# A change to a kernel

A Trainium2 kernel in raw Bass. Each change is traced through the code before it is run; then its result is given, and at the end why.

## The inputs

From the reference program:

~~~python
kernel_name = 'mk_adaln_d2_jaxref_r8_f7acf5'
~~~

The reference program's inputs, by name, type and shape:

~~~text
L0_attn_x: float32 [2, 1024, 256]
L0_attn_Wq: float32 [256, 256]
L0_attn_bq: float32 [256]
L0_attn_Wk: float32 [256, 256]
L0_attn_bk: float32 [256]
L0_attn_Wv: float32 [256, 256]
L0_attn_bv: float32 [256]
L0_ffn_gate_w: float32 [64, 256]
L0_ffn_gu_w: float32 [64, 128, 256]
L0_ffn_dp_w: float32 [64, 256, 64]
L0_ffn_sh_gate_w: float32 [64, 256]
L0_ffn_sh_up_w: float32 [64, 256]
L0_ffn_sh_down_w: float32 [256, 64]
L0_ffn_sh_gate1_w: float32 [1, 256]
L0_c: float32 [2, 256]
L0_wmod: float32 [256, 1536]
L1_attn_W_query: float32 [256, 256]
L1_attn_W_key: float32 [256, 256]
L1_attn_W_value: float32 [256, 256]
L1_attn_W_out: float32 [256, 256]
L1_attn_b_out: float32 [256]
L1_ffn_W_q: float32 [256, 128]
L1_ffn_keys: float32 [2, 64, 64]
L1_ffn_down_embed: float32 [512, 256]
L1_ffn_up_embed: float32 [512, 256]
L1_ffn_gate_w: float32 [256, 1024]
L1_ffn_up_w: float32 [256, 1024]
L1_ffn_down_w: float32 [1024, 256]
L1_c: float32 [2, 256]
L1_wmod: float32 [256, 1536]
~~~

## The kernel

This version passes the check below. Parts that the changes do not touch are left out, as marked.

~~~python
from contextlib import ExitStack
import concourse.bass as bass
from concourse import mybir
F32 = mybir.dt.float32
F32R = mybir.dt.float32r
BF16 = mybir.dt.bfloat16
U32 = mybir.dt.uint32
ALU = mybir.AluOpType
ACT = mybir.ActivationFunctionType
AX = mybir.AxisListType
P = 128
BATCH, SEQ, D = 2, 1024, 256
T = BATCH * SEQ
NT = T // P
TB = SEQ // P
# ... lines 16 to 22 left out
HEADS, HD = 16, 16
# ... lines 24 to 28 left out
HQ = 4
# ... lines 30 to 44 left out
def build(nc, a):
# ... lines 46 to 56 left out
    with ctx:
# ... lines 58 to 493 left out
        with ExitStack() as st:
# ... lines 495 to 905 left out
            def front_vector(dve, at):
# ... lines 907 to 940 left out
                if at == 0:
                    step = b_link(dve)
                    for t in range(NT + 1):
# ... lines 944 to 961 left out
                        if t in (6, 12, 14):
                            statistics((6, 12, 14).index(t))
                        if t in (7, 13, 15):
                            ln_rows(dve, (7, 13, 15).index(t), s_ln, 1)
# ... lines 966 to 1015 left out
        NU = BATCH * HEADS
        NV = NU // HQ
        KR = 6 * HD
        KM = KR + 3
# ... lines 1020 to 1022 left out
        def store_last(engine, half, heads=range(HQ)):
            v, b, cols = NV - 1, BATCH - 1, slice(half * GW, (half + 1) * GW)
            for h in heads:
                u = (v * HQ + h) % HEADS
                at = slice((u % TB) * HD, (u % TB + 1) * HD)
                for dst, r in ((cxt, 32 * h), (zb, 32 * h + HD)):
                    engine.dma_start(dst[at, u // TB, b * SEQ + half * GW:b * SEQ + (half + 1) * GW].bitcast(F32),
                                 cx[r:r + HD, v % 2, cols]).then_inc(s_last[half], 16)
# ... lines 1031 to 1039 left out
        with ExitStack() as vst:
            vs = sb(vst, "v_ones", [P, NU, TB, 2 * HD])
# ... lines 1042 to 1044 left out
            ks = [qk[:, 1, 0:HQ, :], qk[:, 1, HQ:, :], qk_t[:, 1]]
# ... lines 1046 to 1052 left out
            def load_qk(sp, v):
                slot = v % 3
                rows = qk_dram.rearrange("w n (u d) t -> w n d u t", d=HD)
                for r, n in ((0, 3), (3, 2), (5, 1)):
                    for i in range(n):
                        at = slice(r + i, KR, 6)
                        sp.dma_start(qs[slot][at, :, :],
                                     rows[0, i, :, v * HQ:(v + 1) * HQ, :]).then_inc(qk_in[slot], 16)
                        sp.dma_start(ks[slot][at, :, :],
                                     rows[1, 3 - n, :, v * HQ:(v + 1) * HQ, :]).then_inc(qk_in[slot], 16)
            rest = rzb0[:, :, :].rearrange("p k (r n) -> p (k r) n", n=GW)
            s_ln, s_lnt, s_h, s_proj, s_vp, s_p1, s_rest, s_p2, s_p3, s_v, s_ones = [sem(f"e_{n}") for n in
# ... lines 1065 to 1070 left out
            v_tile = lambda t: vs[:, (t // TB) * HEADS:(t // TB + 1) * HEADS, t % TB, 0:HD]
            v_bank = lambda t: ps[:, 6 + (t % 4) // 2 if t < NT // BATCH else 2 + (t % TB) // 2,
                                  (t % 2) * D:(t % 2 + 1) * D].rearrange("p (h d) -> p h d", h=HEADS)
            with ExitStack() as st:
                tiles = [(0, j) for j in range(4)] + [(1, j) for j in range(8)]
                NTI = len(tiles)
                STEPS = NTI * HQ
# ... lines 1078 to 1086 left out
                place = {e: n for n, e in enumerate(entries)}
                ahead = place[0, HQ * TB] + 1 + EARLY
                due = [min(len(entries), ahead + (at * 3 + min(h, 2) + 1) * (HQ * TB + 1) // (3 * NTI)
                           + min(LEAD, at * LEAD // NTI)) for at in range(NV * NTI) for h in range(HQ)]
                p_pre = xn[:, :, :].rearrange("p (r a) d -> p r (a d)", a=2)
                p_post = rzb0[:, :, :].rearrange("p k (r n) -> p (k r) n", n=GW)
                diagonal = [n for n, (g, j) in enumerate(tiles) if j >= 4 * g]
                def p_tiles(at):
                    n = (at % 3) * HQ
                    return p_pre[:, n:n + HQ, :] if n < 8 else p_post
                def p_tile(at, h):
                    n = (at % 3) * HQ + h
                    return p_pre[:, n, :] if n < 8 else p_post[:, n - 8, :]
                hmax = sb(st, "hmax", [P, 2, HQ * TB])
                hrest = sb(st, "hrest", [P, HQ * TB])
                masked = sb(st, "masked", [P, 2, SEQ])
                s_si, s_mx, s_dch, s_mp, s_rows, s_st, s_exp, s_av, s_cx, s_fill, s_msk = [sem(f"f_{n}") for n in
                    ("s", "mx", "dve", "mp", "rows", "st", "exp", "av", "cx", "fill", "msk")]
                s_cst = [sem("f_cst0"), sem("f_cst1")]
                s_bank = [0, 6]
                ST, AV = 2, 5
                VP = NT // BATCH // 2
                def product_at(at):
                    n = at - 2 - 2 * VP
                    return (8 + n // 2, n % 2) if 0 <= n < 16 else None
                def remainder_at(at):
                    n = at - 6 - 2 * VP
                    return 8 + n // 2 if 0 <= n < 16 and n % 2 == 0 else None
                def width(n):
                    g, j = tiles[n]
                    return (4 * g + 4 - max(4 * g, j)) * P
                with nc.Block() as block:
                    @block.sync
                    def _(sp):
                        def rows(v):
                            slot = v % 3
                            sp.wait_ge(s_mx, place[v, HQ * TB] + 1)
                            sp.dma_start(qs[slot][KR:KM, :, :].rearrange("p h (i q) -> p (h i) q", q=P),
                                         mrow[:, :]).then_inc(s_rows, 16)
                        def store(v):
                            b = v // (NV // BATCH)
                            sp.wait_ge(s_cx, 2 * (v + 1))
                            for h in range(HQ):
                                u = (v * HQ + h) % HEADS
                                at = slice((u % TB) * HD, (u % TB + 1) * HD)
                                k = u // TB
                                for dst, r in ((cxt, 32 * h), (zb, 32 * h + HD)):
                                    sp.dma_start(dst[at, k, b * SEQ:(b + 1) * SEQ].bitcast(F32),
                                                 cx[r:r + HD, v % 2, :]).then_inc(s_cst[v % 2], 16)
                        for j in range(NJ):
                            g, w, m = projected(j)
                            b, col = g // GB, (g % GB) * GW
                            if j == 4:
                                for i in range(4):
                                    sp.wait_ge(s_sts[i], 16)
                                load_qk(sp, 0)
                            if j == 8:
                                load_qk(sp, 1)
                            sp.wait_ge(s_p3, j + 1)
                            sp.dma_start(qk_dram[w, :, b * D + m * P:b * D + (m + 1) * P, col:col + GW]
                                         .rearrange("n p c -> p n c"), parts[:, j % 4]).then_inc(s_sts[j % 4], 16)
                        sp.wait_ge(s_proj, NJ)
                        rows(0)
                        for i in range(4):
                            sp.wait_ge(s_sts[i], 16 * 2)
                        load_qk(sp, 2)
                        sp.dma_start(wo[:, :, :], a["wo1"].rearrange("(k p) n -> p k n", p=P)).then_inc(s_wo, 16)
                        sp.dma_start(bo[:, :], a["bo1"]).then_inc(s_wo, 16)
                        for v in range(NV):
                            if v and v + 2 < NV:
                                if v + 2 == NV // BATCH:
                                    for i in range(4):
                                        sp.wait_ge(s_sts[i], 16 * NG)
                                sp.wait_ge(s_st, v * STEPS)
                                load_qk(sp, v + 2)
                            if v:
                                store(v - 1)
                            if v + 1 < NV:
                                rows(v + 1)
                        sp.wait_ge(s_cx, 2 * NV - 1)
# ... lines 1167 to 1177 stand in the diff
                            if j >= 4:
# ... lines 1179 to 1188 stand in the diff
                                pool.wait_ge(s_exp, (at + 1) * HQ)
                                here = p_tiles(at)[:, :, 0:P]
# ... lines 1191 to 1196 stand in the diff
                            at = place[v, n]
                            bank = s_bank[at % 2]
                            if at == 0:
                                pe.wait_ge(s_h, NG - 1)
                                pe.wait_ge(s_v, NT // BATCH)
                            if at >= 2:
                                pe.wait_ge(s_mx, at - 1)
                            if n == HQ * TB:
                                pe.wait_ge(s_mp, v + 1)
                                nc.tensor.transpose(ps[0:3 * HQ * TB, bank, 0:64].bitcast(BF16), mparts[:, :],
                                                    ident_b).then_inc(s_si, 1)
                                return
                            if n == 0:
                                pe.wait_ge(qk_in[v % 3], 12 * 16 * (v // 3 + 1))
                            h, i = divmod(n, TB)
                            k = (i + 1) * P
                            for lo in range(0, k, GW):
                                wd = min(GW, k - lo)
                                out = ps[:, bank + lo // GW, 0:wd]
                                last = nc.tensor.matmul(out, qs[v % 3][0:KR, h, i * P:(i + 1) * P],
                                                        ks[v % 3][0:KR, h, lo:lo + wd], start=True, stop=True)
                            last.then_inc(s_si, 1)
                        def st_tile(v, n, h):
                            g, j = tiles[n]
                            q0 = max(4 * g, j)
                            wd = width(n)
                            s = (v * NTI + n) * HQ + h
                            if n == 0 and h == 0:
# ... lines 1225 to 1233 stand in the diff
                            last = nc.tensor.matmul(out, ks[v % 3][0:KM, h, j * P:(j + 1) * P],
                                                    qs[v % 3][0:KM, h, q0 * P:q0 * P + wd], start=True, stop=True)
                            last.then_inc(s_st, 1)
                        def av_tiles(at):
                            v, n = divmod(at, NTI)
                            g, j = tiles[n]
                            off = (max(4 * g, j) - 4 * g) * P
                            if j == 0 and at:
                                pe.wait_ge(s_cx, 2 * v + g)
                            if n in diagonal:
                                pe.wait_ge(s_msk, v * len(diagonal) + diagonal.index(n) + 1)
                            else:
                                pe.wait_ge(s_exp, (at + 1) * HQ)
                            for h in range(HQ):
                                last = nc.tensor.matmul(ps[32 * h:32 * h + 32, AV, off:GW], vs[:, v * HQ + h, j, :],
                                                        p_tile(at, h)[:, 0:GW - off],
                                                        start=j == 0, stop=j == 4 * g + 3)
                            last.then_inc(s_av, 1)
                        def transposed(g):
                            if g >= GB:
                                pe.wait_ge(s_ln, g - GB + 1)
                            if g >= 2:
                                pe.wait_ge(s_h, g - 1)
                            ln_transposes(g, 0).then_inc(s_lnt, 1)
                        def product(j, k):
                            g, w, m = projected(j)
                            if k == 0 and g and j % 2 == 0:
                                pe.wait_ge(s_h, g)
                            if k == 0 and 8 <= j < 12:
                                pe.wait_ge(s_v, NT // BATCH + 2 * (j - 8) + 2)
                            elif k == 0 and j >= 4:
                                pe.wait_ge(s_rest, j - 3)
                            ins = nc.tensor.matmul(ps[:, 2 + j % 4, :], wqkv1[:, w, k, m * P:(m + 1) * P],
                                                   h_t[:, k, g * GW:(g + 1) * GW], start=k == 0, stop=k == KC - 1)
                            if k == KC - 1:
                                ins.then_inc(s_proj, 1)
                        def valued_late(p, i):
                            t = NT // BATCH + 2 * p + i
                            if i == 0:
                                pe.wait_ge(s_rest, p + 5)
                            for k in range(KC):
                                last = nc.tensor.matmul(ps[:, 2 + p, i * D:(i + 1) * D], h_t[:, k, t * P:(t + 1) * P],
                                                        wqkv1[:, 2, k, :], start=k == 0, stop=k == KC - 1)
                            if i == 1:
                                last.then_inc(s_vp, 1)
                        def valued(g):
                            if g:
                                pe.wait_ge(s_h, g)
                            for m in range(2):
                                if g:
                                    pe.wait_ge(s_v, 4 * (g - 1) + 2 * m + 2)
                                for i in range(2):
                                    t = 4 * g + 2 * m + i
                                    for k in range(KC):
                                        last = nc.tensor.matmul(ps[:, 6 + m, i * D:(i + 1) * D],
                                                                h_t[:, k, t * P:(t + 1) * P], wqkv1[:, 2, k, :],
                                                                start=k == 0, stop=k == KC - 1)
                                last.then_inc(s_vp, 1)
                        for g in range(GB):
                            transposed(g + 1)
                            for j in range(4 * g, 4 * g + 4):
                                for k in range(KC):
                                    product(j, k)
                        transposed(NG - 1)
                        for g in range(GB):
                            valued(g)
                        done = ahead
                        for n, e in enumerate(entries[0:ahead]):
                            max_item(*e)
                            if 2 <= n < 2 + 2 * VP:
                                valued_late((n - 2) // 2, n % 2)
                            if product_at(n):
                                product(*product_at(n))
                        for at in range(NV * NTI):
                            v, n = divmod(at, NTI)
                            for h in range(HQ):
                                st_tile(v, n, h)
                                for e in entries[done:due[at * HQ + h]]:
                                    max_item(*e)
                                done = max(done, due[at * HQ + h])
# ... lines 1314 to 1318 left out
                    def _(act):
# ... lines 1320 to 1354 left out
                        act.wait_ge(s_p3, NJ)
                        for at in range(NV * NTI):
# ... lines 1357 to 1364 left out
                            for h in range(HQ):
                                s = at * HQ + h
                                act.wait_ge(s_st, s + 1)
                                nc.scalar.activation(p_tile(at, h)[:, 0:w], ps[:, ST + s % 3, 0:w], ACT.Exp,
                                                     scale=HD ** -0.5).then_inc(s_exp, 1)
                        context(NV - 1, 1)
                    @block.vector
                    def _(dve):
# ... lines 1373 to 1403 left out
                        def remainder(j):
                            dve.wait_ge(s_p1, j + 1)
                            if j >= 4:
                                dve.wait_ge(s_p3, j - 3)
# ... lines 1408 to 1424 left out
                        dve.wait_ge(s_st, (NV - 2) * STEPS)
# ... lines 1426 to 2080 left out
~~~

## The check

Each version is built for the chip and then run in the instruction-level simulator with its race detector on. The run must end, and the outputs must be finite and agree with the reference within bounds. A version can fail by a data race, a semaphore race, a deadlock, NaN or inf, wrong values, a read of memory that it has not written, or a refusal by the build. The simulator fills memory that was never written with NaN and refuses most reads of bytes that still belong to an earlier tile.

## Change 1, to the kernel above

~~~diff
--- before.py
+++ after.py
@@ -1167,11 +1167,6 @@
                         store_last(sp, 0)
                     @block.gpsimd
                     def _(pool):
-                        nc.gpsimd.memset(vs[:, :, :, HD:], 1.0).then_inc(s_ones, 1)
-                        for s in range(2):
-                            pool.wait_ge(s_ones, s + 1)
-                            nc.gpsimd.memset(ks[s][KR:KM, :, :], 1.0).then_inc(s_ones, 1)
-                        pool.wait_ge(s_ones, 3)
                         ln_pool(pool, 2, range(GB, NG))
                         for j in range(NJ):
                             pool.wait_ge(s_p2, j + 1)
@@ -1179,10 +1174,12 @@
                                 pool.wait_ge(s_sts[j % 4], 16 * (j // 4))
                             nc.gpsimd.tensor_tensor(part3[:, j % 4, :], rest[:, j % 4, :], part2[:, j % 4, :],
                                                     ALU.subtract).then_inc(s_p3, 1)
+                            if j == 7:
+                                nc.gpsimd.memset(vs[:, :, :, HD:], 1.0).then_inc(s_ones, 1)
+                            if j == 11:
+                                nc.gpsimd.memset(ks[0][KR:KM, :, :], 1.0).then_inc(s_ones, 1)
                         pool.wait_ge(s_proj, NJ)
                         pool.wait_ge(s_p3, NJ)
-                        nc.gpsimd.memset(ks[2][KR:KM, :, :], 1.0).then_inc(s_fill, 1)
-                        pool.wait_ge(s_fill, 1)
                         for v in range(NV):
                             for n in diagonal:
                                 at = v * NTI + n
@@ -1191,6 +1188,9 @@
                                 nc.gpsimd.affine_select(here, here, pattern=[[0, HQ], [1, P]], base=0,
                                                         channel_multiplier=-1, compare_op=ALU.is_ge,
                                                         fill=0.0).then_inc(s_msk, 1)
+                                if v == 0 and n in diagonal[2:4]:
+                                    other = 1 + diagonal[2:4].index(n)
+                                    nc.gpsimd.memset(ks[other][KR:KM, :, :], 1.0).then_inc(s_fill, 1)
                     @block.tensor
                     def _(pe):
                         def max_item(v, n):
@@ -1225,9 +1225,9 @@
                                 pe.wait_ge(s_rows, 16 * (v + 1))
                             if s == 0:
                                 pe.wait_ge(s_rest, NJ)
-                                pe.wait_ge(s_ones, 3)
-                            if s == 2 * STEPS:
-                                pe.wait_ge(s_fill, 1)
+                                pe.wait_ge(s_ones, 2)
+                            if s in (STEPS, 2 * STEPS):
+                                pe.wait_ge(s_fill, s // STEPS)
                             if s >= 3:
                                 pe.wait_ge(s_exp, s - 2)
                             out = ps[:, ST + s % 3, 0:wd]
~~~

### Trace

**Step 1. The hunks.**
- Hunk 1 removes from the head of the Pool block the memsets of `vs[:, :, :, HD:]`, `ks[0][KR:KM]` and `ks[1][KR:KM]`, and the Pool waits on `s_ones` for 1, 2 and 3.
- Hunk 2a issues the `vs` memset after the `j == 7` subtract and the `ks[0]` memset after the `j == 11` subtract. Each adds 1 to `s_ones`.
- Hunk 2b removes the `ks[2]` memset and `pool.wait_ge(s_fill, 1)` ahead of the mask loop.
- Hunk 3 issues the memsets of `ks[1]` and `ks[2]` inside the mask loop at `v == 0`, each adding 1 to `s_fill`.
- Hunk 4 makes TensorE wait for `s_ones >= 2` at `s == 0` and for `s_fill >= s // STEPS` at `STEPS` and `2 * STEPS`.

**Step 2. Constants.** NU = 32, NV = 8, KR = 96, KM = 99, NTI = 12, STEPS = 48. With `tiles` of four `(0, j)` and eight `(1, j)`, `diagonal` = [0, 1, 2, 3, 8, 9, 10, 11], and `diagonal[2:4]` = [2, 3]. So `other` is 1 at n = 2 and 2 at n = 3. `product_at` runs j from 8 to 15, so NJ = 16 and both `j == 7` and `j == 11` occur. The four memsets have the same operands as before (SBUF, start partition 96 for `ks`), which Pool may write.

**Step 3. Counts.** `s_ones` receives two increments and the one printed wait asks for 2. Could different increments meet it? The value 2 needs both, so the wait is exact. `s_fill` receives two increments; TensorE waits for 1 at s = 48 and for 2 at s = 96. The wait for 2 needs both. The wait for 1 is the question of step 4.

**Step 4. Which memset meets `s_fill >= 1`?** Pool's stream at v = 0 is: wait `s_exp >= 12`, select n = 2, memset `ks[1]` (+1), wait `s_exp >= 16`, select n = 3, memset `ks[2]` (+1). No Pool wait on `s_fill` lies between the two memsets. The Trainium skill, "GPSIMD Engine Reference", warns that consecutive Pool instructions are no barrier between Q7 cores, since each core starts its share of the next instruction once it has finished its share of the present one. It also says an instruction completes when all eight cores are done. Each core therefore finishes its share of the `ks[1]` memset before it begins later instructions, and both memsets write partitions 96 to 98, which one core serves. The `ks[2]` memset cannot complete ahead of the `ks[1]` memset on that reading, so the value 1 belongs to `ks[1]`. The same shape already stands in `s_msk` and `s_p3`, which Pool increments repeatedly while other engines wait for intermediate values, but the closing argument is the per-core order.

**Step 5. Readers of the ones rows.** `st_tile` reads `ks[v % 3][0:KM]`.
- v = 0 reads `ks[0]` from s = 0, behind `pe.wait_ge(s_ones, 2)`.
- v = 1 reads `ks[1]` from s = 48, behind `s_fill >= 1`.
- v = 2 reads `ks[2]` from s = 96, behind `s_fill >= 2`.
- v = 3 to 7 reuse the slots later in TensorE's stream, after those waits.

`max_item` reads only `[0:KR]`, and `load_qk` writes `slice(r + i, KR, 6)`, below partition 96. Neither touches rows 96 to 98. The DVE wait `s_st >= (NV - 2) * STEPS` comes far after all four memsets are consumed.

**Step 6. Readers of the `vs` ones.** `av_tiles` reads `vs[:, v * HQ + h, j, :]` after `s_msk` or `s_exp`, which follow the first `st_tile` and hence `s_ones >= 2`. The value half is written through `v_tile`, columns `0:HD`, while the memset writes columns `HD:`. Both may now be in flight together on different engines, on disjoint bytes: each block of 32 elements splits into 16 and 16. The lines that write `v_tile` are left out; disjointness carries this access.

**Step 7. Deadlock.** Does TensorE's wait at s = 0 depend on anything after it? The `ks[0]` memset follows `pool.wait_ge(s_p2, 12)` and `s_sts[3] >= 32`. TensorE already waits for `s_rest >= NJ` at s = 0, and `remainder(15)` waits `s_p3 >= 12`, the `j == 11` subtract. The memset is the next Pool instruction with no wait in front, so it follows freely. The `s_fill` increments need `s_exp >= 12` and `>= 16`, that is `s_st` up to 16, all issued before s = 48. `act.wait_ge(s_p3, NJ)` depends on the j loop only, and the memsets add no waits to it. No cycle forms.

**Step 8. Earlier users of the memset bytes.** `vs` is freshly allocated; `ks[0]` and `ks[1]` are views of `qk`, `ks[2]` of `qk_t`. The first three memsets move later, so whatever ordered them after earlier users at the head of the block still does. The `ks[2]` memset formerly stood behind `s_proj >= NJ` and `s_p3 >= NJ`, which suggests that `qk_t` aliases storage used by the projection; both waits remain and precede the mask loop. Could a later memset overwrite something placed there meanwhile? The definitions of `qk`, `qk_t` and `parts` are left out. In the printed lines rows 96 to 98 of `ks` have no other writer, and `rows(v)` writes `qs`, the other index of the tensor.

**Step 9. Removed waits and Pool neighbours.** The removed `pool.wait_ge(s_ones, 3)` ordered the memsets before `ln_pool`, which now runs before any of them; its body is left out. The removed `pool.wait_ge(s_fill, 1)` separated the `ks[2]` memset from the first `affine_select`. The selects work in place on `p_tiles(at)`, views of `xn` and `rzb0`, not on `ks`. The neighbours of the `j == 7` and `j == 11` memsets are subtracts that read `rest` and `part2` and write `part3`; none reads `vs` or `ks`. No Pool instruction reads what a memset wrote, so the cross-core hazard has no read to act on. The two `s_ones` memsets are unchained but write different tensors.

**Step 10. Weighing.** No fault follows from the printed lines. Every reader of the ones sits behind a wait whose count matches, the values written are unchanged, and no space is added. The riskiest new access is the read of `ks[1][0:KM]` at s = 48, closed by `pe.wait_ge(s_fill, s // STEPS)` together with Pool's per-core order; a semaphore race would be reported there if two unchained Pool increments counted as interchangeable. Second is an alias hidden in the omitted definitions. The version is expected to pass.

Verdict before the run: it passes the check (chance of passing: 82 in 100).

### Result

The version failed with a data race.

~~~text
RaceCondition: Serialization hazard (Pool instruction with Q7 core 6 writing SBUF partitions 96-111 then Pool instruction with Q7 core 0 writing SBUF partitions 96-111): the earlier instruction is Pool instruction #238 and engine Pool is only synchronized with Pool instructions through #233 when the current instruction issues; two Q7 cores both reading, or both writing, the same 16 SBUF partitions at the same time can corrupt data and hang the Pool engine (seen on trn2 hardware). Make the Pool engine wait for the earlier instruction's completion before it issues the current one.
Earlier instruction:
I-3885 :  PL TensorTensor wait:S[e_st3]>=32 out=[dt.bfloat16@parts_set+5632:[[6144, 128], [1, 512]]] in=[dt.float32@rzb0_set+1536:[[2048, 128], [1, 512]], dt.bfloat16@parts_set+5120:[[6144, 128], [1, 512]]] op=AluOpType.subtract  update:S[e_p3]++1
Current instruction:
I-3886 :  PL Memset out=[dt.bfloat16@qk_set+1581056:[[16384, 3], [1, 4096]]] mode=Const constant=16256  update:S[e_ones]++1
~~~

## Trying a fix

Pool counts its Q7 cores from an operand's start partition. The j == 11 subtract (#238) writes `part3` on 128 partitions, so core 6 has 96-111. The `ks[0][KR:KM]` memset starts at partition 96, so core 0 has them. The change put that memset directly behind the subtract, with Pool synchronized only through #233; different tensors do not help. The j == 12 subtract behind it has the mirrored fault. In the mask loop, `ks[1]` and `ks[2]` each stand between full-height selects without a wait for Pool's own instructions. The removed waits on `s_ones` and `s_fill` had fenced such pairs. Each `ks` memset needs a wait for the preceding full-height instruction and one for itself. At the memsets, `s_p3`, `s_msk`, `s_ones` and `s_fill` already count these, and the deferral stays.

~~~diff
--- before.py
+++ after.py
@@ -1178,5 +1178,7 @@
                                 nc.gpsimd.memset(vs[:, :, :, HD:], 1.0).then_inc(s_ones, 1)
                             if j == 11:
+                                pool.wait_ge(s_p3, j + 1)
                                 nc.gpsimd.memset(ks[0][KR:KM, :, :], 1.0).then_inc(s_ones, 1)
+                                pool.wait_ge(s_ones, 2)
                         pool.wait_ge(s_proj, NJ)
                         pool.wait_ge(s_p3, NJ)
@@ -1191,5 +1193,7 @@
                                 if v == 0 and n in diagonal[2:4]:
                                     other = 1 + diagonal[2:4].index(n)
+                                    pool.wait_ge(s_msk, diagonal.index(n) + 1)
                                     nc.gpsimd.memset(ks[other][KR:KM, :, :], 1.0).then_inc(s_fill, 1)
+                                    pool.wait_ge(s_fill, other)
                     @block.tensor
                     def _(pe):
~~~

The waits ask for `s_p3` 12, `s_ones` 2, `s_msk` 3 and 4, and `s_fill` 1 and 2. Each count comes from Pool instructions already issued, so no cycle forms, and the second `s_fill` increment is now ordered after the first. The `vs` memset starts at partition 0, as the subtracts do. What remains is a left-out line: an alias of `vs` or `ks`, or a start partition inside `ln_pool`. A pass is likely. Chance of passing: 87 in 100.

The patched version passed the check.

The run confirms that the data race is gone and that no second fault shows in the simulator; the patched version was not run on a chip. The patch cures the fault and keeps all four memsets deferred. It gives up the overlap of Pool's cores across the three `ks` memsets. The message named only the subtract before `ks[0]`; the other five waits were not tested one by one.

## Why change 1 failed

The rule that decides comes from the message: two Q7 cores must not both write, or both read, the same 16 partitions at the same time, even in different tensors. The Trainium skill, "GPSIMD Engine Reference", says consecutive Pool instructions are no barrier. Before the change, Pool's own waits on `s_ones`, `s_p3` and `s_fill` kept these lines apart. The message reports corruption and hangs on trn2.

The trace in hindsight. Step 9 went wrong: "No Pool instruction reads what a memset wrote, so the cross-core hazard has no read to act on." It assumed that the hazard needs shared bytes and a read. Step 4 said that one core serves partitions 96 to 98; that holds between two memsets of one shape, not across all Pool instructions, since the core depends on the start partition. Step 7's "no wait in front" is true and settles the deadlock, but it names the missing wait that is the fault. Step 10's "No fault follows from the printed lines" is false: the start partitions and the missing Pool waits are printed. It ranked the read of `ks[1]` as the riskiest new access and overlooked the memsets' Pool neighbours.

The diff showed the sign: the old block chained `pool.wait_ge(s_ones, s + 1)` between memsets of disjoint bytes, and fenced them with `s_ones >= 3` and `s_fill >= 1` from Pool work with no printed use of `ks`. Step 8 traced `s_p3 >= NJ` only to a possible alias. The counts in steps 2, 3, 5 and 7 recount correctly. In the patched version `pool.wait_ge(s_fill, other)` also makes step 4's order of the two increments explicit.

To carry over. When two Pool compute instructions have operands with different start partitions, check whether two different Q7 cores both write, or both read, the same 16 partitions. If they do, Pool must be synchronized with the earlier instruction's completion before it issues the later one, even where the tensors are disjoint. A moved instruction needs this check against the Pool instructions before it and after it. Before accepting the removal of same-engine Pool waits between unrelated tensors, find what they guarded.
